# A change to a kernel

A Trainium2 kernel in raw Bass. Each change is traced through the code before it is run; then its result is given, and at the end why.

## The inputs

From the reference program:

~~~python
kernel_name = 'mk_decoder_postln_d1_seqx_r8_73bae4'
~~~

The reference program's inputs, by name, type and shape:

~~~text
x: float32 [8, 56, 128]
ctx_768: float32 [8, 1500, 96]
L0_attn_Wq: float32 [128, 128]
L0_attn_Wk: float32 [128, 128]
L0_attn_Wv: float32 [128, 128]
L0_attn_Wo: float32 [128, 128]
L0_attn_bo: float32 [128]
L0_attn_proj: float32 [16, 32, 8]
L0_xattn_Wq: float32 [128, 1024]
L0_xattn_Wk: float32 [96, 1024]
L0_xattn_Wv: float32 [96, 1024]
L0_xattn_Wo: float32 [1024, 128]
L0_xattn_bo: float32 [128]
L0_ffn_w_gate: int32 [384, 128]
L0_ffn_w_up: int32 [384, 128]
L0_ffn_w_down: int32 [128, 384]
~~~

## The kernel

This version passes the check below. Parts that the changes do not touch are left out, as marked.

~~~python
from contextlib import ExitStack
import concourse.bass as bass
from concourse import mybir
F32 = mybir.dt.float32
F32R = mybir.dt.float32r
I32 = mybir.dt.int32
ALU = mybir.AluOpType
ACT = mybir.ActivationFunctionType
AX = mybir.AxisListType
B, S, D = 8, 56, 128
SLOT = 64
PAIRS = B // 2
H = 16
DK = D // H
M = 32
G = 4
HG = H // G
KVW = HG * DK + HG
SELF_EPS = 1e-6
C, NCTX = 96, 1500
KT, KP = 12, 125
XD = 64
Q = H * S
QH = Q // 2
QT = Q // 128
# ... lines 26 to 28 left out
HID = 384
HC = HID // 128
LN_EPS = 1e-5
SUM_P = 112
MAXES = [(j, c) for c in range(3) for j in range(QT)]
# ... lines 34 to 36 left out
        for u, at in enumerate([(0, 0), (0, 2), (1, 0), (1, 2)]):
            plan[at] = ("transpose", u)
        places = sorted([(t, p) for t in range(2, 10) for p in (1, 3)] + [(t, 2) for t in range(3, 8)])
        for at, what in zip(places, MAXES):
# ... lines 41 to 51 left out
def program(nc, x, ctx_in, sWq, sWk, sWv, sWo, sbo, proj, xWq, xWk, xWv, xWo, xbo, w_gate, w_up, w_down, out):
    with ExitStack() as stack:
# ... lines 54 to 59 left out
        ident = sb("ident", [128, 128])
        block_mask = sb("block_mask", [128, KVW])
        half_norm = sb("half_norm", [128, H])
        minus_half = sb("minus_half", [128, PAIRS])
        wT_self = sb("wT_self", [128, 4, 128])
# ... lines 65 to 67 left out
        wqk = sb("wqk", [128, H, C])
        wvo = sb("wvo", [C, H, D])
        ffn_int = sb("ffn_int", [128, 3, HC, 128], I32)
        ffn_nat = sb("ffn_nat", [128, 3, HC, 128])
        ffnT = sb("ffnT", [128, 3, HC, 128])
        x_sb = sb("x_sb", [128, PAIRS, D])
        half_sq = sb("half_sq", [128, 2, PAIRS, H])
        feat_max = sb("feat_max", [128, 2, PAIRS, H])
        feat_shift = sb("feat_shift", [128, 2, PAIRS, H])
        den = sb("den", [128, PAIRS, G, HG])
        rden = sb("rden", [128, PAIRS, G, HG])
        merged = sb("merged", [128, PAIRS, D])
        mergedT = sb("mergedT", [128, PAIRS, D])
        y1 = sb("y1", [128, PAIRS, D])
        stats1 = sb("stats1", [128, PAIRS, 6])
        mv1 = sb("mv1", [128, PAIRS, 2])
        ve1 = sb("ve1", [128, PAIRS])
        rstd1 = sb("rstd1", [128, PAIRS])
        x1 = sb("x1", [128, PAIRS, D])
        x1b = sb("x1b", [128, PAIRS, D])
        x1T = sb("x1T", [128, 512])
        q_all = sb("q_all", [C, B, Q])
# ... lines 90 to 94 left out
        q_hi = [sb("q_hi0", [C + 1, Q], F32R)]
# ... lines 96 to 108 left out
        def early(name, shape, dt=F32):
# ... lines 110 to 112 left out
        projT = early("projT", [128, 512])
        kq_scaled = early("kq_scaled", [128, 2, 512])
        kq_sq = early("kq_sq", [128, 2, 512])
        v_masked = early("v_masked", [128, PAIRS, 2, G, KVW])
        phi = early("phi", [128, 2, PAIRS, H, M])
        kv = early("kv", [128, PAIRS, G, 2, KVW])
        phiqT = early("phiqT", [128, PAIRS, G, 128])
        wq_nat = early("wq_nat", [128, H * XD])
        wk_nat = early("wk_nat", [C, H * XD])
        wv_nat = early("wv_nat", [C, H * XD])
        wo_nat = early("wo_nat", [128, 8, D])
# ... lines 124 to 126 left out
        xT = early("xT", [128, 512])
# ... lines 128 to 138 left out
        y2 = sb("y2", [128, D])
        x2 = sb("x2", [128, D])
# ... lines 141 to 143 left out
        hidT = sb("hidT", [128, HC, 128])
# ... lines 145 to 149 left out
        PR = range(PAIRS)
        XW = [(n, j) for n in (0, 1) for j in PR]
        AB = [(i, par) for i in range(2) for par in range(2)]
        def xw(n, j):
            return ("xw", (n, j)), "dve"
        def wt(w, i):
# ... lines 156 to 198 stand in the diff
        setup = {"act": sem("act_setup"), "dve": sem("dve_setup"), "pool": sem("pool_setup"), "pe": sem("pe_setup")}
        ORDER = {"act": ACT_SETUP, "dve": DVE_SETUP, "pool": POOL_SETUP, "pe": [n for n, _ in FILLS]}
        COUNT = {e: {n: i + 1 for i, n in enumerate(names)} for e, names in ORDER.items()}
        said = {e: 0 for e in ORDER}
        def done(engine, ins, name):
            assert ORDER[engine][said[engine]] == name, (engine, name, ORDER[engine][said[engine]])
            said[engine] += 1
            ins.then_inc(setup[engine], 1)
        def after(eng, engine, name):
            eng.wait_ge(setup[engine], COUNT[engine][name])
# ... lines 209 to 214 left out
        xvo_landed = sem("xvo_landed")
        ffn_landed = sem("ffn_landed")
# ... lines 217 to 255 left out
        def slots(plan):
            n, number = 0, {}
            for at in sorted(plan):
                number[at] = n
                n += 2 if plan[at][0] == "down" else 1
# ... lines 261 to 277 left out
        def _(sp):
            after(sp, "pool", "x_zero")
            for par in range(2):
                sp.dma_start(x_sb[SLOT * par:SLOT * par + S, :, :],
# ... lines 282 to 291 stand in the diff
            def work(b, par, load):
                if load:
                    wait(sp, cthi_ready, TU * (b + 1))
                    wait(sp, nat_ready, b + 1)
                    src = ctx_in[b + 2].rearrange("(p t) c -> p t c", t=KT)
                    sp.dma_start(ctx_nat[:, par], src).then_inc(ctx_landed[par], 16)
                if not (isinstance(b, int) and b == B - 1):
                    sp.wait_ge(maxrow_ready, b + 2)
                    place_maxima(1 - par)
                sp.wait_ge(u_ready, b + 1)
                sp.dma_start(sums[:], u[C:C + 1, :].rearrange("a (p n) -> a p n", p=SUM_P)).then_inc(sums_landed, 16)
                sp.wait_ge(rsums_ready, b + 1)
                sp.dma_start(rsum_row[0:1, :].rearrange("a (p n) -> a p n", p=SUM_P), rsums[:]).then_inc(rrow_landed, 16)
            sp.wait_ge(maxrow_ready, 1)
            place_maxima(0)
            with sp.Fori(0, 3) as k:
# ... lines 308 to 311 left out
            sp.wait_ge(out_steps, out_step(PAIRS - 1, "x3"))
            for par in range(2):
                sp.dma_start(out.rearrange("(j p) i d -> p i j d", p=2)[par],
                             x3[SLOT * par:SLOT * par + S, :, :]).then_inc(stored, 16)
            sp.wait_ge(stored, 32)
        @block.gpsimd
        def _(pool):
# ... lines 319 to 335 left out
            for hl in range(HG):
                rows = slice(M * hl, M * hl + M)
                after(pool, "pool", ("wide", hl - 1) if hl else "minus_half")
                for g in range(G):
                    last = pool.tensor_copy(proj_wide[rows, g, HG * g + hl, :], proj_sb[rows, g, :])
                done("pool", last, ("wide", hl))
# ... lines 342 to 346 left out
            for par in range(2):
                after(pool, "pool", ("ones", par - 1) if par else ("mask", HG - 1))
                for j in PR:
                    last = pool.memset(v_masked[SLOT * par:SLOT * par + S, j, par, :, HG * DK:], 1.0)
                done("pool", last, ("ones", par))
# ... lines 352 to 355 left out
            after(pool, "pool", "ones_nat0")
            done("pool", pool.memset(ct_hi[0][C:C + 1, :].bitcast(F32), 1.0), "ones0")
            after(pool, "pool", "ones0")
            def split_queries(b, par):
                pool.wait_ge(qhi_ready, b + 1)
                if isinstance(b, int) and b == 0:
                    after(pool, "act", "q0_full1")
                pool.sem_inc(pool_waited, 1)
                pool.tensor_tensor(q_lo[par][:], q_all[:, b, :], q_hi[par][0:C, :].bitcast(F32),
                                   ALU.subtract).then_inc(qlo_ready, 1)
            def split_context(b, par):
                pool.wait_ge(ctx_landed[par], 16 * landing(b, par))
                pool.wait_ge(nathi_ready, b + 1)
# ... lines 369 to 371 left out
            def normalize(b, par):
# ... lines 373 to 377 left out
                pool.tensor_tensor(u_norm[:, :, par, 0:S], u[0:C, :].rearrange("c (h i) -> c h i", h=H),
                                   rsum_all[:].rearrange("c (h i) -> c h i", h=H), ALU.mult).then_inc(unorm_ready, 1)
# ... lines 380 to 403 left out
            with pool.Fori(0, 3) as k:
# ... lines 405 to 411 left out
                rstd(k, 0, "ve")
# ... lines 413 to 415 left out
            rstd(PAIRS - 1, 0, "ve")
            rstd(PAIRS - 1, 1, "ve3")
        @block.scalar
        def _(act):
            act.dma_start(w_self[:, 1, :], sWk).then_inc(wkq_landed, 16)
            act.dma_start(w_self[:, 0, :], sWq).then_inc(wkq_landed, 16)
# ... lines 422 to 451 stand in the diff
                src = bank(("wT", (w, i)))[:, 0:4 * width].rearrange("p (n c) -> p n c", n=4)
                evacuate(dst[:, 4 * i:4 * i + 4, :], ("wT", (w, i)), src)
            def qk_copy(i, par):
                dst = wqk[:, 8 * i:8 * i + 8, :].rearrange("p (n two) c -> p two n c", two=2)[:, par]
                src = bank(("wqk", (i, par)))[:, 0:4 * C].rearrange("p (n c) -> p n c", n=4)
                evacuate(dst, ("wqk", (i, par)), src, scale=float(XD) ** -0.5)
            def vo_copy(i, par):
                dst = wvo[:, 8 * i:8 * i + 8, :].rearrange("p (n two) d -> p two n d", two=2)[:, par]
                src = bank(("wvo", (i, par)))[0:C, :].rearrange("p (n d) -> p n d", n=4)
                evacuate(dst, ("wvo", (i, par)), src)
# ... lines 462 to 469 left out
            def collect(b):
                act.wait_ge(pv_done, KT * (b + 1))
                wait(act, unorm_ready, b)
                act.activation(u[:].rearrange("c (s q) -> c s q", s=2), acc[0:C + 1, :, 0:QH],
                               ACT.Copy).then_inc(u_ready, 1)
            def tanh(pair, slot, at):
                act.wait_ge(mx_filled, slot + 1)
                act.activation(tanh_g[:], mx[at % 2][:, 0:HID], ACT.Tanh, scale=0.5).then_inc(tanh_ready, 1)
            def work(b, par, base, prep, pair, landed):
                plan = ring_plan(prep, pair is not None)
                number = slots(plan)
                for t in range(KT):
# ... lines 482 to 486 left out
                    act.activation(p_full[t % 2][:].rearrange("k (s q) -> k s q", s=2), sc[t % 2][0:KP, :, 0:QH],
                                   ACT.Exp).then_inc(p_ready, 1)
# ... lines 489 to 491 left out
                    act.activation(p_hi[t % 3][:].rearrange("k (s q) -> k s q", s=2), sc[t % 2][0:KP, :, 0:QH],
                                   ACT.Exp).then_inc(phi_ready, 1)
                    for p in range(4):
                        what = plan.get((t, p))
                        if what and what[0] == "gate":
                            tanh(pair, base + number[(t, p)], number[(t, p)])
                    if t == 1 and not (isinstance(b, int) and b == 0):
# ... lines 499 to 505 stand in the diff
            weight_copy("k", 0)
            exp_features(0, 3)
            qk_copy(0, 0)
            exp_features(1, 0)
            qk_copy(0, 1)
            weight_copy("q", 1)
            exp_features(1, 1)
            weight_copy("k", 1)
            weight_copy("v", 0)
            exp_features(1, 2)
            weight_copy("v", 1)
            qk_copy(1, 0)
            exp_features(1, 3)
            context_hi(0, 0, 0, 0)
            qk_copy(1, 1)
            for unit in range(1, TU):
                context_hi(0, 0, unit, unit)
# ... lines 523 to 541 stand in the diff
            sequence_loop(act, work)
            collect(B - 1)
            tanh(PAIRS - 1, LAST_BASE + FINAL.index("gate"), FINAL.index("gate"))
        @block.vector
# ... lines 546 to 551 stand in the diff
            for n, name in enumerate(("kT", "qT")):
                after(dve, "pe", name)
                done("dve", dve.tensor_scalar(kq_scaled[:, n], bank(name), float(DK) ** -0.5, None, ALU.mult), name)
# ... lines 555 to 560 left out
            def feature_max(n, j):
                name = ("xw", (n, j))
                after(dve, "pe", name)
                xw = bank(name).rearrange("p (h m) -> p h m", h=H)
                done("dve", dve.tensor_reduce(feat_max[:, n, j], xw, AX.X, ALU.max), ("fmax", (n, j)))
            def feature_shift(n, j):
                name = ("xw", (n, j))
                xw = bank(name).rearrange("p (h m) -> p h m", h=H)
                after(dve, "dve", ("fmax", (n, j)))
                done("dve", dve.tensor_tensor(feat_shift[:, n, j], half_sq[:, n, j], feat_max[:, n, j], ALU.add),
                     ("shift", (n, j)))
                after(dve, "dve", ("shift", (n, j)))
                done("dve", dve.tensor_tensor(phi[:, n, j], xw,
                                              feat_shift[:, n, j].unsqueeze(2).broadcast_to([128, H, M]),
                                              ALU.subtract), name)
# ... lines 576 to 593 stand in the diff
                add_eps(*XW[i])
                feature_max(*XW[4 + i])
                feature_shift(*XW[4 + i])
            after(dve, "pool", ("mask", HG - 1))
            for j in PR:
                context_lo(0, 0, j, j)
                after(dve, "pe", ("kv", j))
                src = bank(("kv", j))[:, 0:G * 2 * KVW].rearrange("p (n c) -> p n c", c=KVW)
                done("dve", dve.tensor_tensor(kv[:, j].rearrange("p g s c -> p (g s) c"), src,
# ... lines 603 to 609 stand in the diff
                    rows = slice(SLOT * par, SLOT * par + SLOT)
                    done("dve", dve.tensor_scalar(den[rows, j], num[rows, :, par, HG * DK:], float(M) * SELF_EPS, None,
                                                  ALU.add), ("den" if par else "den0", j))
                after(dve, "dve", ("den", j))
                done("dve", dve.reciprocal(rden[:, j], den[:, j]), ("rden", j))
                after(dve, "dve", ("rden", j))
                for par in range(2):
                    rows = slice(SLOT * par, SLOT * par + SLOT)
                    done("dve", dve.tensor_tensor(
                        merged[rows, j].rearrange("p (g h d) -> p g h d", g=G, h=HG),
# ... lines 620 to 653 stand in the diff
            def join_maxima(b, slot):
                dve.wait_ge(mx_freed, slot)
                dve.tensor_reduce(max_neg[:], max_part[:], AX.X, ALU.max, negate=True).then_inc(maxneg_ready, 1)
            def copy_maxima(b, slot, at):
                dve.wait_ge(mx_filled, slot + 1)
                dve.tensor_copy(max_row[:], mx[at % 2][0:QT, 0:128]).then_inc(mx_freed, 1)
# ... lines 660 to 672 left out
            def layer_norm_stats(pair, src, tail):
                dve.bn_stats(stats2[:], src).then_inc(out_steps, 1)
                dve.wait_ge(out_steps, out_step(pair, "stats" + tail))
                dve.sem_inc(dve_waited, 1)
                step(pair, dve.bn_aggr(mv2[:], stats2[:]), "aggr" + tail)
                step(pair, dve.tensor_scalar(ve2[:], mv2[:, 1:2], LN_EPS, None, ALU.add), "ve" + tail)
# ... lines 679 to 704 left out
            def queries_hi(b, par):
                wait(dve, scores_ready, KT * (b - 1))
                dve.tensor_copy(q_hi[par][0:C, :], q_all[:, b, :]).then_inc(qhi_ready, 1)
            def work(b, par, base, prep, pair, landed):
                plan = ring_plan(prep, pair is not None)
                number = slots(plan)
                if prep:
                    if isinstance(b, int):
                        after(dve, "act", ("qk", H - 1))
                    queries_hi(b + 1, 1 - par)
                for t in range(KT):
                    for p in range(4):
# ... lines 717 to 720 left out
                        (kind, what), at = plan[(t, p)], number[(t, p)]
                        if kind == "transpose":
                            context_lo(b + 1, 1 - par, base + at, what)
                        elif kind == "max":
                            chunk_max(base + at, at, *what)
                            if what == MAXES[-1]:
                                join_maxima(b + 1, base + at + 1)
                        elif kind == "maxrow":
                            copy_maxima(b + 1, base + at, at)
                        else:
                            output(kind, pair, base + at, at)
                    if t == 3 and not (isinstance(b, int) and b == 0):
                        reciprocals(b - 1)
                    if t == 7 and pair is not None:
                        finish_norm(pair, x2[:], 1, "x2")
                if pair is not None:
                    finish_norm(pair, x3[:, pair, :], 2, "x3")
            after(dve, "dve", ("q0", 1))
            after(dve, "act", "q0_hi0")
            dve.sem_inc(qhi_ready, 1)
            for n, (j, c) in enumerate(MAXES):
                chunk_max(TU + n, TU + n, j, c)
            join_maxima(0, PREP_SLOTS - 1)
            done("dve", dve.tensor_tensor(x1b[:], x1[:], xbo_sb[:].unsqueeze(1).broadcast_to([128, PAIRS, D]),
                                          ALU.add), "x1b")
# ... lines 746 to 755 left out
        def _(pe):
            def fill(name):
                n = FILL_AT[name]
                if n >= len(banks):
                    before, engine = FILLS[n - len(banks)]
                    after(pe, engine, before)
                return banks[n % len(banks)]
            def mm(dst, lhsT, rhs, start=True, stop=True):
                return pe.matmul(dst, lhsT, rhs, start=start, stop=stop, skip_group_check=True)
            after(pe, "pool", "ident")
            pe.wait_ge(x_landed, 32)
            dst = fill("xT")
            for j in PR:
                last = pe.transpose(dst[:, 128 * j:128 * j + 128], x_sb[:, j], ident[:])
            done("pe", last, "xT")
            def self_weights(name, first):
                dst = fill(name)
                for n in range(2):
                    last = pe.transpose(dst[:, 128 * n:128 * n + 128], w_self[:, first + n], ident[:])
# ... lines 775 to 788 stand in the diff
                after(pe, "dve", "qT" if n else "kT")
                done("pe", mm(fill(("xw", (n, j))), kq_scaled[:, n, 128 * j:128 * j + 128], projT[:]), ("xw", (n, j)))
            def weight_transposes(w, i):
                src = {"q": wq_nat, "k": wk_nat, "v": wv_nat}[w]
                width = D if w == "q" else C
                dst = fill(("wT", (w, i)))
                for n in range(4):
                    cols = slice(128 * (4 * i + n), 128 * (4 * i + n) + 128)
                    last = pe.transpose(dst[:, width * n:width * n + width], src[:, cols], ident[0:width, 0:width])
                done("pe", last, ("wT", (w, i)))
            def head_products(name, i, par, lhs, rhs, lhs_width, width):
                dst = fill((name, (i, par)))
                rows = slice(XD * par, XD * par + XD)
                for n in range(4):
# ... lines 803 to 823 stand in the diff
                ring(slot)
                pe.wait_ge(ctx_landed[par], 16 * landed)
                for n in range(KT // TU):
                    last = pe.transpose(mx[unit % 2][0:C, KP * n:KP * n + KP], ctx_nat[:, par, 3 * unit + n],
                                        ident[0:KP, 0:KP])
                last.then_inc(mx_filled, 1)
            def max_scores(b, par, slot, at, j, c):
# ... lines 831 to 833 left out
                mm(mx[at % 2][:, 0:KC], q_hi[par][0:C, 128 * j:128 * j + 128],
                   ct_hi[par][0:C, KC * c:KC * c + KC]).then_inc(mx_filled, 1)
            def turn_maxima(b, slot, at):
                ring(slot)
                pe.wait_ge(maxneg_ready, b + 1)
                pe.transpose(mx[at % 2][0:QT, 0:128], max_neg[:], ident[:]).then_inc(mx_filled, 1)
            def scores(g, t, par, half):
                dst = sc[t % 2][0:KP, half, 0:QH]
                cols, keys = slice(QH * half, QH * half + QH), slice(t, NCTX, KT)
                keys = slice(KP * t, KP * t + KP)
                mm(dst, ct_hi[par][:, keys], q_hi[par][:, cols], True, False)
                mm(dst, ct_lo[par][:, keys], q_hi[par][0:C, cols], False, False)
                last = mm(dst, ct_hi[par][0:C, keys], q_lo[par][:, cols], False, True)
                if half:
                    last.then_inc(scores_ready, 1)
            def context_sum(t, par, half):
# ... lines 850 to 853 left out
                last = mm(dst, cn_hi[par][:, t], p_lo[t % 3][:, cols], False, t == KT - 1)
                if half:
                    last.then_inc(pv_done, 1)
            def output(what, pair, slot, at):
                ring(slot)
                dst = mx[at % 2]
                if what == "out":
                    pe.wait_ge(unorm_ready, 2 * pair + 2)
                    for h in range(H):
                        last = mm(dst[:, 0:D], u_norm[:, h].rearrange("c p s -> c (p s)"), wvo[:, h], h == 0, h == H - 1)
                if what == "x2T":
                    pe.wait_ge(out_steps, out_step(pair, "x2"))
                    last = pe.transpose(dst[:, 0:128], x2[:], ident[:])
                if what in ("gate", "up"):
                    pe.wait_ge(out_steps, out_step(pair, "x2T"))
                    for c in range(HC):
                        last = mm(dst[:, 128 * c:128 * c + 128], ffnT[:, 0 if what == "gate" else 1, c], x2T[:])
                if what == "down":
                    pe.wait_ge(out_steps, out_step(pair, "hid"))
                    for c in range(HC):
                        last = mm(dst[:, 0:D], hidT[:, c], ffnT[:, 2, c], c == 0, c == HC - 1)
                last.then_inc(mx_filled, 2 if what == "down" else 1)
# ... lines 876 to 922 left out
            def products_vo(i, par):
                head_products("wvo", i, par, wvT, wo_nat, C, D)
            def key_values(j):
                after(pe, "dve", ("eps", (0, j)))
                dst = fill(("kv", j))
                for g in range(G):
                    last = mm(dst[:, 2 * KVW * g:2 * KVW * (g + 1)].rearrange("p (s c) -> p s c", s=2),
                              phi[:, 0, j, HG * g:HG * g + HG, :].rearrange("p h m -> p (h m)"), v_masked[:, j, :, g, :])
                done("pe", last, ("kv", j))
            def turn_phiq(j):
                after(pe, "dve", ("eps", (1, j)))
                dst = fill(("phiqT", j))
                for g in range(G):
                    last = pe.transpose(dst[:, 128 * g:128 * g + 128],
                                        phi[:, 1, j, HG * g:HG * g + HG, :].rearrange("p h m -> p (h m)"), ident[:])
                done("pe", last, ("phiqT", j))
            def numerators(j):
                after(pe, "act", ("phiqT", j))
                after(pe, "dve", ("kv", j))
                dst = fill(("num", j))
                for g in range(G):
                    last = mm(dst[:, 2 * KVW * g:2 * KVW * (g + 1)], phiqT[:, j, g, :],
                              kv[:, j, g].rearrange("p s c -> p (s c)"))
                done("pe", last, ("num", j))
# ... lines 947 to 972 stand in the diff
            transposed_context(1)
            products_qk(1, 1)
            key_values(1)
            key_values(2)
            transposed_context(2)
# ... lines 978 to 1001 stand in the diff
                dst = fill(("q0", i))
# ... lines 1003 to 1010 stand in the diff
            def other_queries(h):
                dst = fill(("qk", h))[0:C, 0:(B - 1) * S].rearrange("c (b s) -> c b s", b=B - 1)
                done("pe", mm(dst, wqk[:, h], others), ("qk", h))
# ... lines 1014 to 1023 stand in the diff
            for t in (KT - 2, KT - 1):
                for half in range(2):
                    sum_step(B - 1, t, 1, half)
# ... lines 1027 to 1031 left out
_OUTS = [((B, S, D), 'float32')]
# ... lines 1033 to 1050 left out
~~~

## The check

Each version is built for the chip and then run in the instruction-level simulator with its race detector on. The run must end, and the outputs must be finite and agree with the reference within bounds. A version can fail by a data race, a semaphore race, a deadlock, NaN or inf, wrong values, a read of memory that it has not written, or a refusal by the build. The simulator fills memory that was never written with NaN and refuses most reads of bytes that still belong to an earlier tile. The race detector takes semaphore waits and drains, with what follows from them, as order. Queue order serves between TensorE's matmuls and transposes, except in the row-tile case below; on another engine it does not order a compute instruction's write after an earlier compute instruction's read, whatever the distance. It also counts as data races, when nothing orders them, two engines on one PSUM bank and 32-partition quadrant, reads included; two matmuls from different row tiles of one tiling mode into one bank and quadrant; and two Pool instructions in which different Q7 cores both read or both write the same 16 partitions, the cores being counted from each operand's start partition. A wait on an engine's compute instruction covers its earlier compute instructions. Most reads of SBUF or PSUM bytes last written under another tensor's name are refused, padding included.

## Change 1, to the kernel above

~~~diff
--- before.py
+++ after.py
@@ -156,43 +156,48 @@
             return ("wT", (w, i)), "act"
         def of_heads(name, i, par):
             return (name, (i, par)), "act"
-        FILLS = ([("xT", "act"), ("wT_kq", "dve"), ("projT", "act"), ("kT", "dve"), ("qT", "dve"), xw(0, 0),
-                  ("wT_vo", "act"), ("v", "act"), ("norm", "dve"), xw(0, 1), wt("q", 0), xw(0, 2), wt("k", 0), xw(0, 3),
-                  of_heads("wqk", 0, 0), xw(1, 0), of_heads("wqk", 0, 1), wt("q", 1), xw(1, 1), wt("k", 1), wt("v", 0),
-                  xw(1, 2), wt("v", 1), of_heads("wqk", 1, 0), xw(1, 3), (("kv", 0), "dve"), of_heads("wqk", 1, 1)]
-                 + [(("kv", j), "dve") for j in PR[1:]]
-                 + [(("phiqT", 0), "act")]
-                 + [f for j in PR[1:] for f in ((("phiqT", j), "act"), (("num", j - 1), "dve"))]
-                 + [(("num", PAIRS - 1), "dve")]
-                 + [f for j, n in zip(PR, AB) for f in ((("wvo", n), "act"), (("mergedT", j), "act"),
-                                                        (("self", j), "dve"))]
-                 + [(("ffnT", i), "act") for i in range(3)]
-                 + [(("x1T", 0), "dve")]
-                 + [(("q0", i), "dve" if i else "act") for i in range(2)]
-                 + [(("x1T", j), "act") for j in PR[1:]]
-                 + [(("qk", h), "act") for h in range(H)])
+        def act_(name, i):
+            return (name, i), "act"
+        def dve_(name, i):
+            return (name, i), "dve"
+        FILLS = ([("xT", "dve"), ("wT_kq", "dve"), ("kT", "dve"), ("projT", "act"), ("qT", "dve"), xw(0, 0),
+                  dve_("norm", 0), xw(0, 1), ("wT_vo", "act"), dve_("norm", 1), ("v", "act"), xw(0, 2), wt("q", 0),
+                  xw(0, 3), wt("k", 0), xw(1, 0), of_heads("wqk", 0, 0), xw(1, 1), of_heads("wqk", 0, 1), wt("q", 1),
+                  xw(1, 2), wt("k", 1), wt("v", 0), xw(1, 3), wt("v", 1), of_heads("wqk", 1, 0),
+                  dve_("kv", 0), of_heads("wqk", 1, 1), dve_("kv", 1), dve_("kv", 2), dve_("kv", 3),
+                  act_("phiqT", 0), act_("phiqT", 1), dve_("num", 0), act_("phiqT", 2), dve_("num", 1),
+                  act_("phiqT", 3), dve_("num", 2), act_("mergedT", 0), dve_("num", 3), dve_("self", 0),
+                  act_("mergedT", 1), of_heads("wvo", 0, 0), dve_("self", 1), act_("mergedT", 2), dve_("x1T", 0),
+                  of_heads("wvo", 0, 1), dve_("self", 2), act_("q0", 0), dve_("q0", 1), act_("mergedT", 3),
+                  of_heads("wvo", 1, 0), dve_("self", 3), of_heads("wvo", 1, 1)]
+                 + [act_("x1T", j) for j in PR[1:]] + [act_("ffnT", i) for i in range(3)]
+                 + [act_("qk", h) for h in range(H)])
         FILL_AT = {name: i for i, (name, _) in enumerate(FILLS)}
-        ACT_SETUP = (["xT", "projT", "square0", "square1", "wT_vo", "v0", "v", ("exp", (0, 0)), ("exp", (0, 1)),
+        ACT_SETUP = (["projT", "square0", "square1", ("exp", (0, 0)), "wT_vo", "v0", "v", ("exp", (0, 1)),
                       ("wT", ("q", 0)), ("exp", (0, 2)), ("wT", ("k", 0)), ("exp", (0, 3)), ("wqk", (0, 0)),
                       ("exp", (1, 0)), ("wqk", (0, 1)), ("wT", ("q", 1)), ("exp", (1, 1)), ("wT", ("k", 1)),
                       ("wT", ("v", 0)), ("exp", (1, 2)), ("wT", ("v", 1)), ("wqk", (1, 0)), ("exp", (1, 3)),
                       ("wqk", (1, 1))]
                      + [("phiqT", j) for j in PR]
-                     + [s for j, n in zip(PR, AB) for s in (("wvo", n), ("mergedT", j))]
-                     + [("ffnT", i) for i in range(3)]
-                     + ["q0_hi0", ("q0", 0), "q0_full1"] + [("x1T", j) for j in PR[1:]]
+                     + [("mergedT", 0), ("mergedT", 1), ("wvo", (0, 0)), ("mergedT", 2), ("wvo", (0, 1)),
+                        "q0_hi0", ("q0", 0), ("mergedT", 3), "q0_full1", ("wvo", (1, 0)), ("wvo", (1, 1))]
+                     + [("x1T", j) for j in PR[1:]] + [("ffnT", i) for i in range(3)]
                      + [("qk", h) for h in range(H)])
-        DVE_SETUP = (["wT_kq", "kT", "qT"] + [("fmax", (0, 0))] + ["norm", "xbias"]
-                     + [("shift", (0, 0)), ("xw", (0, 0))]
-                     + [s for n in XW[1:4] for s in (("fmax", n), ("shift", n), ("xw", n))]
+        def numerator_steps(j):
+            return [("den0", j), ("den", j), ("rden", j), ("num0", j), ("num", j)]
+        def residual_steps(j):
+            return [("self", j), ("stats", j), ("aggr", j)]
+        DVE_SETUP = (["xT", "wT_kq", "kT", "qT"]
+                     + [s for i in range(2) for s in (("fmax", XW[i]), ("norm", i), ("shift", XW[i]), ("xw", XW[i]))]
+                     + ["xbias"]
+                     + [s for n in XW[2:4] for s in (("fmax", n), ("shift", n), ("xw", n))]
                      + [s for i in range(4) for s in (("eps", XW[i]), ("fmax", XW[4 + i]), ("shift", XW[4 + i]),
                                                       ("xw", XW[4 + i]))]
                      + [s for j in PR for s in (("kv", j), ("eps", (1, j)))]
-                     + [s for j in PR for s in (("den0", j), ("den", j), ("rden", j), ("num0", j), ("num", j))]
-                     + [("ffn", i) for i in range(3)]
-                     + [s for j in PR for s in [("self", j), ("stats", j), ("aggr", j)] + (["ve0"] if j == 0 else [])]
-                     + ["ve", ("x1", 0), ("x1T", 0)] + [("x1", j) for j in PR[1:]] + [("q0", 1)]
-                     + ["x1b"])
+                     + numerator_steps(0) + numerator_steps(1) + numerator_steps(2)
+                     + residual_steps(0) + ["ve0"] + numerator_steps(3) + residual_steps(1)
+                     + [("x1", 0), ("x1T", 0)] + residual_steps(2) + [("q0", 1)] + residual_steps(3)
+                     + ["ve"] + [("x1", j) for j in PR[1:]] + [("ffn", i) for i in range(3)] + ["x1b"])
         POOL_SETUP = (["x_zero", "ident0", "ident", "wide_zero", "norm0", "norm1", "norm2", "mask0", "v_zero",
                        "minus_half"] + [("wide", hl) for hl in range(HG)] + [("mask", hl) for hl in range(HG)]
                       + [("ones", 0), ("ones", 1), "unorm_zero", "ones_nat0", "ones0", "rstd0", "rstd", "ones_nat1", "ones1"])
@@ -282,10 +287,15 @@
                              x.rearrange("(j p) i d -> p i j d", p=2)[par]).then_inc(x_landed, 16)
             sp.dma_start(w_self[:, 2, :], sWv).then_inc(wvo_landed, 16)
             sp.dma_start(w_self[:, 3, :], sWo).then_inc(wvo_landed, 16)
+            sp.dma_start(wv_nat[:], xWv).then_inc(xvo_landed, 16)
+            sp.dma_start(wo_nat[:], xWo.rearrange("(n p) d -> p n d", p=128)).then_inc(xvo_landed, 16)
             for dst, bias in ((sbo_sb, sbo), (xbo_sb, xbo)):
                 sp.dma_start(dst[:], bias.rearrange("(a d) -> a d", a=1).broadcast_to([128, D])).then_inc(bias_landed, 16)
             for b in range(2):
                 sp.dma_start(ctx_nat[:, b], ctx_in[b].rearrange("(p t) c -> p t c", t=KT)).then_inc(ctx_landed[b], 16)
+            sp.dma_start(ffn_int[:, 0], w_gate.rearrange("(c p) d -> p c d", p=128)).then_inc(ffn_landed, 16)
+            sp.dma_start(ffn_int[:, 1], w_up.rearrange("(c p) d -> p c d", p=128)).then_inc(ffn_landed, 16)
+            sp.dma_start(ffn_int[:, 2], w_down.rearrange("p (c h) -> p c h", c=HC)).then_inc(ffn_landed, 16)
             def place_maxima(par):
                 sp.dma_start(q_hi[par][C:C + 1, :].rearrange("a (j q) -> a j q", j=QT).bitcast(F32),
                              max_row[:, :].bitcast(F32)).then_inc(maxrow_landed, 16)
@@ -422,30 +432,25 @@
             act.dma_start(proj_sb[:], proj.rearrange("(g h) m d -> (h m) g d", g=G)).then_inc(proj_landed, 16)
             act.dma_start(wq_nat[:], xWq).then_inc(xqk_landed, 16)
             act.dma_start(wk_nat[:], xWk).then_inc(xqk_landed, 16)
-            act.dma_start(wv_nat[:], xWv).then_inc(xvo_landed, 16)
-            act.dma_start(wo_nat[:], xWo.rearrange("(n p) d -> p n d", p=128)).then_inc(xvo_landed, 16)
-            act.dma_start(ffn_int[:, 0], w_gate.rearrange("(c p) d -> p c d", p=128)).then_inc(ffn_landed, 16)
-            act.dma_start(ffn_int[:, 1], w_up.rearrange("(c p) d -> p c d", p=128)).then_inc(ffn_landed, 16)
-            act.dma_start(ffn_int[:, 2], w_down.rearrange("p (c h) -> p c h", c=HC)).then_inc(ffn_landed, 16)
             def evacuate(dst, name, src, step=None, scale=1.0):
                 after(act, "pe", name)
                 done("act", act.activation(dst, src, ACT.Copy, scale=scale), step or name)
             def bank(name):
                 return banks[FILL_AT[name] % len(banks)]
-            evacuate(xT[:], "xT", bank("xT"))
             evacuate(projT[:], "projT", bank("projT"))
             for n, step in enumerate(("kT", "qT")):
                 after(act, "dve", step)
                 done("act", act.activation(kq_sq[:, n], kq_scaled[:, n], ACT.Square), f"square{n}")
+            def exp_features(n, j):
+                after(act, "dve", ("xw", (n, j)))
+                done("act", act.activation(phi[:, n, j], phi[:, n, j], ACT.Exp), ("exp", (n, j)))
+            exp_features(0, 0)
             evacuate(wT_self[:, 2:4], "wT_vo", bank("wT_vo")[:, 0:256].rearrange("p (n d) -> p n d", n=2))
             after(act, "pool", ("ones", 1))
             for par in range(2):
                 rows = slice(SLOT * par, SLOT * par + S)
                 src = bank("v").rearrange("p (j g c) -> p j g c", j=PAIRS, g=G)[rows]
                 evacuate(v_masked[rows, :, par, :, 0:HG * DK], "v", src, "v" if par else "v0")
-            def exp_features(n, j):
-                after(act, "dve", ("xw", (n, j)))
-                done("act", act.activation(phi[:, n, j], phi[:, n, j], ACT.Exp), ("exp", (n, j)))
             def weight_copy(w, i):
                 dst = {"q": wqT, "k": wkT, "v": wvT}[w]
                 width = D if w == "q" else C
@@ -499,7 +504,6 @@
                         collect(b - 1)
                     if t == 4 and prep:
                         context_rows_hi(b + 1, 1 - par, landed)
-            exp_features(0, 0)
             exp_features(0, 1)
             weight_copy("q", 0)
             exp_features(0, 2)
@@ -523,19 +527,26 @@
             for j in PR:
                 evacuate(phiqT[:, j], ("phiqT", j), bank(("phiqT", j)).rearrange("p (g s) -> p g s", g=G))
             context_rows_hi(0, 0, 1)
-            for j, n in zip(PR, AB):
-                vo_copy(*n)
+            def merged_copy(j):
                 evacuate(mergedT[:, j], ("mergedT", j), bank(("mergedT", j))[:, 0:128])
+            merged_copy(0)
+            merged_copy(1)
+            vo_copy(0, 0)
+            merged_copy(2)
+            vo_copy(0, 1)
+            half = [bank(("q0", i))[0:C, :].rearrange("c (h s) -> c h s", s=SLOT)[:, :, 0:S] for i in range(2)]
+            evacuate(q_hi[0][0:C, 0:QH].rearrange("c (h i) -> c h i", i=S), ("q0", 0), half[0], "q0_hi0")
+            evacuate(q_all[:, 0, 0:QH].rearrange("c (h i) -> c h i", i=S), ("q0", 0), half[0])
+            merged_copy(3)
+            after(act, "dve", ("q0", 1))
+            evacuate(q_all[:, 0, QH:].rearrange("c (h i) -> c h i", i=S), ("q0", 1), half[1], "q0_full1")
+            vo_copy(1, 0)
+            vo_copy(1, 1)
+            for j in PR[1:]:
+                evacuate(x1T[:, 128 * j:128 * j + 128], ("x1T", j), bank(("x1T", j))[:, 0:128])
             for i in range(3):
                 src = bank(("ffnT", i))[:, 0:HID].rearrange("p (c n) -> p c n", c=HC)
                 evacuate(ffnT[:, i], ("ffnT", i), src)
-            half = [bank(("q0", i))[0:C, :].rearrange("c (h s) -> c h s", s=SLOT)[:, :, 0:S] for i in range(2)]
-            evacuate(q_hi[0][0:C, 0:QH].rearrange("c (h i) -> c h i", i=S), ("q0", 0), half[0], "q0_hi0")
-            evacuate(q_all[:, 0, 0:QH].rearrange("c (h i) -> c h i", i=S), ("q0", 0), half[0])
-            after(act, "dve", ("q0", 1))
-            evacuate(q_all[:, 0, QH:].rearrange("c (h i) -> c h i", i=S), ("q0", 1), half[1], "q0_full1")
-            for j in PR[1:]:
-                evacuate(x1T[:, 128 * j:128 * j + 128], ("x1T", j), bank(("x1T", j))[:, 0:128])
             for h in range(H):
                 src = bank(("qk", h))[0:C, 0:(B - 1) * S].rearrange("c (b s) -> c b s", b=B - 1)
                 evacuate(q_all[:].rearrange("c b (h i) -> c b h i", h=H)[:, 1:B, h, :], ("qk", h), src)
@@ -546,6 +557,8 @@
         def _(dve):
             def bank(name):
                 return banks[FILL_AT[name] % len(banks)]
+            after(dve, "pe", "xT")
+            done("dve", dve.tensor_copy(xT[:], bank("xT")), "xT")
             after(dve, "pe", "wT_kq")
             done("dve", dve.tensor_copy(wT_self[:, 0:2], bank("wT_kq")[:, 0:256].rearrange("p (n d) -> p n d", n=2)),
                  "wT_kq")
@@ -576,18 +589,19 @@
             def add_eps(n, j):
                 after(dve, "act", ("exp", (n, j)))
                 done("dve", dve.tensor_scalar(phi[:, n, j], phi[:, n, j], SELF_EPS, None, ALU.add), ("eps", (n, j)))
-            feature_max(*XW[0])
-            after(dve, "pe", "norm")
-            done("dve", dve.tensor_copy(half_sq[:], bank("norm")[:, 0:2 * PAIRS * H].rearrange(
-                "p (n j h) -> p n j h", n=2, j=PAIRS)), "norm")
+            for n in range(2):
+                feature_max(*XW[n])
+                after(dve, "pe", ("norm", n))
+                done("dve", dve.tensor_copy(half_sq[:, n], bank(("norm", n))[:, 0:PAIRS * H].rearrange(
+                    "p (j h) -> p j h", j=PAIRS)), ("norm", n))
+                after(dve, "dve", ("norm", n))
+                feature_shift(*XW[n])
             dve.wait_ge(bias_landed, 32)
             dve.wait_ge(x_landed, 32)
             after(dve, "pe", "xT")
             done("dve", dve.tensor_tensor(x_sb[:], x_sb[:], sbo_sb[:].unsqueeze(1).broadcast_to([128, PAIRS, D]),
                                           ALU.add), "xbias")
-            after(dve, "dve", "norm")
-            feature_shift(*XW[0])
-            for n in XW[1:4]:
+            for n in XW[2:4]:
                 feature_max(*n)
                 feature_shift(*n)
             for i in range(4):
@@ -603,7 +617,7 @@
                                               block_mask[:].unsqueeze(1).broadcast_to([128, G * 2, KVW]), ALU.mult),
                      ("kv", j))
                 add_eps(1, j)
-            for j in PR:
+            def self_attention(j):
                 after(dve, "pe", ("num", j))
                 num = bank(("num", j))[:, 0:G * 2 * KVW].rearrange("p (g s c) -> p g s c", g=G, s=2)
                 for par in range(2):
@@ -620,34 +634,41 @@
                         num[rows, :, par, 0:HG * DK].rearrange("p g (h d) -> p g h d", h=HG),
                         rden[rows, j].unsqueeze(3).broadcast_to([SLOT, G, HG, DK]), ALU.mult),
                         ("num" if par else "num0", j))
-            dve.wait_ge(ffn_landed, 48)
-            for i in range(3):
-                done("dve", dve.tensor_scalar(ffn_nat[:, i], ffn_int[:, i], 1.0 / 127.0, None, ALU.mult), ("ffn", i))
-            for j in PR:
+            def residual(j):
                 after(dve, "pe", ("self", j))
                 done("dve", dve.tensor_tensor(y1[:, j], bank(("self", j))[:, 0:D], x_sb[:, j], ALU.add), ("self", j))
                 after(dve, "dve", ("self", j))
                 done("dve", dve.bn_stats(stats1[:, j], y1[:, j]), ("stats", j))
                 after(dve, "dve", ("stats", j))
                 done("dve", dve.bn_aggr(mv1[:, j], stats1[:, j]), ("aggr", j))
-                if j == 0:
-                    after(dve, "dve", ("aggr", 0))
-                    done("dve", dve.tensor_scalar(ve1[:, 0:1], mv1[:, 0:1, 1], LN_EPS, None, ALU.add), "ve0")
-            after(dve, "dve", ("aggr", PAIRS - 1))
-            done("dve", dve.tensor_scalar(ve1[:, 1:], mv1[:, 1:, 1], LN_EPS, None, ALU.add), "ve")
             def layer_norm(j):
                 done("dve", dve.tensor_scalar(x1[:, j], y1[:, j], mv1[:, j, 0:1], rstd1[:, j:j + 1], ALU.subtract,
                                               ALU.mult), ("x1", j))
+            self_attention(0)
+            self_attention(1)
+            self_attention(2)
+            residual(0)
+            after(dve, "dve", ("aggr", 0))
+            done("dve", dve.tensor_scalar(ve1[:, 0:1], mv1[:, 0:1, 1], LN_EPS, None, ALU.add), "ve0")
+            self_attention(3)
+            residual(1)
             after(dve, "pool", "rstd0")
             layer_norm(0)
             after(dve, "pe", ("x1T", 0))
             done("dve", dve.tensor_copy(x1T[:, 0:128], bank(("x1T", 0))[:, 0:128]), ("x1T", 0))
+            residual(2)
+            after(dve, "pe", ("q0", 1))
+            done("dve", dve.tensor_copy(q_hi[0][0:C, QH:].rearrange("c (h i) -> c h i", i=S),
+                                        bank(("q0", 1))[0:C, :].rearrange("c (h s) -> c h s", s=SLOT)[:, :, 0:S]), ("q0", 1))
+            residual(3)
+            after(dve, "dve", ("aggr", PAIRS - 1))
+            done("dve", dve.tensor_scalar(ve1[:, 1:], mv1[:, 1:, 1], LN_EPS, None, ALU.add), "ve")
             after(dve, "pool", "rstd")
             for j in PR[1:]:
                 layer_norm(j)
-            after(dve, "pe", ("q0", 1))
-            done("dve", dve.tensor_copy(q_hi[0][0:C, QH:].rearrange("c (h i) -> c h i", i=S),
-                                        bank(("q0", 1))[0:C, :].rearrange("c (h s) -> c h s", s=SLOT)[:, :, 0:S]), ("q0", 1))
+            dve.wait_ge(ffn_landed, 48)
+            for i in range(3):
+                done("dve", dve.tensor_scalar(ffn_nat[:, i], ffn_int[:, i], 1.0 / 127.0, None, ALU.mult), ("ffn", i))
             def chunk_max(slot, at, j, c):
                 dve.wait_ge(mx_filled, slot + 1)
                 dve.tensor_reduce(max_part[:, j, c:c + 1], mx[at % 2][:, 0:KC], AX.X, ALU.max).then_inc(mx_freed, 1)
@@ -775,14 +796,14 @@
                 done("pe", last, name)
             pe.wait_ge(wkq_landed, 32)
             self_weights("wT_kq", 0)
+            after(pe, "dve", "xT")
+            after(pe, "dve", "wT_kq")
+            done("pe", mm(fill("kT"), wT_self[:, 1], xT[:]), "kT")
             after(pe, "pool", ("wide", HG - 1))
             dst = fill("projT")
             for g in range(G):
                 last = pe.transpose(dst[:, 128 * g:128 * g + 128], proj_wide[:, g].rearrange("p h d -> p (h d)"), ident[:])
             done("pe", last, "projT")
-            after(pe, "act", "xT")
-            after(pe, "dve", "wT_kq")
-            done("pe", mm(fill("kT"), wT_self[:, 1], xT[:]), "kT")
             done("pe", mm(fill("qT"), wT_self[:, 0], xT[:]), "qT")
             def random_features(n, j):
                 after(pe, "act", "projT")
@@ -803,21 +824,24 @@
                     last = mm(dst[0:lhs_width, width * n:width * n + width], lhs[rows, 4 * i + n, :],
                               rhs[rows, 4 * i + n, :])
                 done("pe", last, (name, (i, par)))
-            random_features(*XW[0])
+            def half_norms(n):
+                after(pe, "pool", "norm2")
+                after(pe, "act", f"square{n}")
+                dst = fill(("norm", n))
+                for j in PR:
+                    last = mm(dst[:, j * H:j * H + H], kq_sq[:, n, 128 * j:128 * j + 128], half_norm[:])
+                done("pe", last, ("norm", n))
+            random_features(0, 0)
+            half_norms(0)
+            random_features(0, 1)
             pe.wait_ge(wvo_landed, 32)
             self_weights("wT_vo", 2)
+            half_norms(1)
             after(pe, "act", "wT_vo")
             dst = fill("v")
             for j in PR:
                 last = mm(dst[:, 128 * j:128 * j + 128], xT[:, 128 * j:128 * j + 128], wT_self[:, 2])
             done("pe", last, "v")
-            after(pe, "pool", "norm2")
-            dst = fill("norm")
-            for n, j in XW:
-                after(pe, "act", f"square{n}")
-                at = (n * PAIRS + j) * H
-                last = mm(dst[:, at:at + H], kq_sq[:, n, 128 * j:128 * j + 128], half_norm[:])
-            done("pe", last, "norm")
             def ring(slot):
                 wait(pe, mx_freed, slot - 1)
             def context_transposes(b, par, slot, unit, landed):
@@ -947,26 +971,31 @@
             def x1_transpose(j):
                 after(pe, "dve", ("x1", j))
                 done("pe", pe.transpose(fill(("x1T", j))[:, 0:128], x1[:, j], ident[:]), ("x1T", j))
-            random_features(0, 1)
+            def turn_merged(j):
+                after(pe, "dve", ("num", j))
+                done("pe", pe.transpose(fill(("mergedT", j))[:, 0:128], merged[:, j], ident[:]), ("mergedT", j))
+            def project(j):
+                after(pe, "act", ("mergedT", j))
+                done("pe", mm(fill(("self", j))[:, 0:D], mergedT[:, j], wT_self[:, 3]), ("self", j))
+            random_features(0, 2)
             pe.wait_ge(xqk_landed, 32)
             weight_transposes("q", 0)
-            random_features(0, 2)
+            random_features(0, 3)
             weight_transposes("k", 0)
-            random_features(0, 3)
+            random_features(1, 0)
             after(pe, "act", ("wT", ("k", 0)))
             products_qk(0, 0)
-            random_features(1, 0)
+            random_features(1, 1)
             products_qk(0, 1)
             weight_transposes("q", 1)
-            random_features(1, 1)
+            random_features(1, 2)
             weight_transposes("k", 1)
             pe.wait_ge(xvo_landed, 32)
             weight_transposes("v", 0)
-            random_features(1, 2)
+            random_features(1, 3)
             weight_transposes("v", 1)
             after(pe, "act", ("wT", ("k", 1)))
             products_qk(1, 0)
-            random_features(1, 3)
             transposed_context(0)
             after(pe, "act", "v")
             key_values(0)
@@ -978,24 +1007,23 @@
             key_values(3)
             transposed_context(3)
             turn_phiq(0)
-            for j in PR[1:]:
-                turn_phiq(j)
-                numerators(j - 1)
-            numerators(PAIRS - 1)
+            turn_phiq(1)
+            numerators(0)
+            turn_phiq(2)
+            numerators(1)
+            turn_phiq(3)
+            numerators(2)
+            turn_merged(0)
+            numerators(3)
+            project(0)
+            turn_merged(1)
             after(pe, "act", ("wT", ("v", 1)))
-            for j, n in zip(PR, AB):
-                products_vo(*n)
-                after(pe, "dve", ("num", j))
-                done("pe", pe.transpose(fill(("mergedT", j))[:, 0:128], merged[:, j], ident[:]), ("mergedT", j))
-                after(pe, "act", ("mergedT", j))
-                done("pe", mm(fill(("self", j))[:, 0:D], mergedT[:, j], wT_self[:, 3]), ("self", j))
-            for i in range(3):
-                after(pe, "dve", ("ffn", i))
-                dst = fill(("ffnT", i))
-                for c in range(HC):
-                    last = pe.transpose(dst[:, 128 * c:128 * c + 128], ffn_nat[:, i, c], ident[:])
-                done("pe", last, ("ffnT", i))
+            products_vo(0, 0)
+            project(1)
+            turn_merged(2)
             x1_transpose(0)
+            products_vo(0, 1)
+            project(2)
             after(pe, "dve", ("x1T", 0))
             after(pe, "act", ("wqk", AB[-1]))
             for i in range(2):
@@ -1003,8 +1031,18 @@
                 for h in range(8):
                     last = mm(dst[0:C, SLOT * h:SLOT * h + SLOT], wqk[:, 8 * i + h], x1T[:, 0:SLOT])
                 done("pe", last, ("q0", i))
+            turn_merged(3)
+            products_vo(1, 0)
+            project(3)
+            products_vo(1, 1)
             for j in PR[1:]:
                 x1_transpose(j)
+            for i in range(3):
+                after(pe, "dve", ("ffn", i))
+                dst = fill(("ffnT", i))
+                for c in range(HC):
+                    last = pe.transpose(dst[:, 128 * c:128 * c + 128], ffn_nat[:, i, c], ident[:])
+                done("pe", last, ("ffnT", i))
             after(pe, "act", ("x1T", PAIRS - 1))
             after(pe, "pool", "ones0")
             others = x1T[:].rearrange("p (b s) -> p b s", b=B)[:, 1:B, 0:S]
@@ -1014,10 +1052,12 @@
             late = 3
             for n, (j, c) in enumerate(MAXES):
                 max_scores(0, 0, TU + n, TU + n, j, c)
-                if n < H - late:
-                    other_queries(n)
+                early = H - late
+                for h in range(early * n // len(MAXES), early * (n + 1) // len(MAXES)):
+                    other_queries(h)
+            other_queries(H - late)
             turn_maxima(0, PREP_SLOTS - 1, PREP_SLOTS - 1)
-            for h in range(H - late, H):
+            for h in range(H - late + 1, H):
                 other_queries(h)
             after(pe, "act", ("qk", H - 1))
             sequence_loop(pe, work)
~~~

### Trace

1. Hunks in order.
 - FILLS, ACT_SETUP and DVE_SETUP are reordered. "xT" moves to the DVE and "norm" splits into ("norm", 0) and ("norm", 1). The bank rotation `FILL_AT % len(banks)` shifts throughout.
 - The SP queue takes the xWv, xWo and ffn loads, and the ACT queue loses them.
 - ACT: the xT copy is removed, exp(0,0) moves before wT_vo, and merged, vo, q0, x1T and ffnT copies are reordered.
 - DVE: it copies xT, splits the half_sq copy, interleaves self_attention and residual, and moves the ffn scaling late.
 - PE: kT comes before projT, half_norms are split, the tail is reordered, and the qk products are spread among the maxima.

2. Do the engine orders match their name lists, since `done` asserts?
 - PE issues xT, wT_kq, kT, projT, qT, xw00, norm0, xw01, wT_vo, norm1, v, xw02, and so on. The tail is phiq0, phiq1, num0, phiq2, num1, phiq3, num2, mergedT0, num3, self0, mergedT1, wvo00, self1, mergedT2, x1T0, wvo01, self2, q0 0, q0 1, mergedT3, wvo10, self3, wvo11, x1T1..3, ffnT0..2, qk. That is FILLS.
 - ACT's tail is mergedT0, mergedT1, wvo00, mergedT2, wvo01, q0_hi0, (q0,0), mergedT3, q0_full1, wvo10, wvo11, x1T1..3, ffnT, qk. It matches.
 - DVE's numerator and residual steps match, with ve0 after aggr0 and "ve" after aggr3. No assertion fires.

3. Numbering of FILLS: xT 0, projT 3, xw00 5, norm0 6, wT_vo 8, norm1 9, v 10, kv0 26, kv3 30, phiq0 31, num0 33, num3 39, self0 40, x1T0 45, wvo01 46, self2 47, (q0,0) 48, (q0,1) 49, mergedT3 50, wvo10 51, self3 52, wvo11 53, x1T1..3 54..56, ffnT 57..59, qk from 60. `len(banks)` is in left-out lines. PSUM has 8 banks, and the two mx tiles are used by transposed_context while the fills run, so six is likely; later steps check other sizes too.

4. Deadlock at the front? norm0 needs square0, which needs dve kT; PE issued kT before. exp(0,0) needs dve xw00, hence norm0, which PE issues before wT_vo. ACT's wT_vo then follows, and PE's v waits on it. norm1 needs square1, which precedes exp(0,0) on ACT. No cycle.

5. Deadlock at the tail? self3 needs act mergedT3. ACT reaches it after (q0,0), which needs PE's q0 0, which needs dve x1T0. DVE reaches x1T0 after residual(1), whose self1 (fill 43) precedes x1T0 (45) on PE. residual(2) needs self2, issued before q0. residual(3) needs self3, and mergedT3 precedes `after(act, "dve", ("q0", 1))` on ACT. No cycle. The new qk loop has early = 13 over 21 maxima, so it covers h 0..12, then 13, then 14 and 15: each head once.

6. New operands: the DVE copying xT from PSUM to SBUF is legal. half_sq[:, n] is read by feature_shift only after ("norm", n): norm0 is waited on before XW[0], and norm1 before XW[4] onward. v reads xT after PE already waited on `after(pe, "dve", "xT")`. The loads of wv_nat and wo_nat keep `xvo_landed` 32, and ffn keeps 48. wT_self 2:4 is evacuated before mergedT on ACT, which project waits for. All ordered by printed lines.

7. Bank release: each fill waits for one name on one engine. Does any bank have two readers on different engines? Yes, (q0,1). DVE reads it in `dve.tensor_copy(q_hi[0][0:C, QH:]...bank(("q0", 1))`. ACT reads it afterwards:
 `after(act, "dve", ("q0", 1))`
 `evacuate(q_all[:, 0, QH:]..., ("q0", 1), half[1], "q0_full1")`.
 FILLS lists `dve_("q0", 1)`, so the next fill of that bank waits only for the DVE, the earlier of the two readers. Is ACT's read covered some other way?

8. With six banks, fill 49 is in bank 1, and the next user is fill 55, x1T(2), by `pe.transpose(fill(("x1T", j))[:, 0:128], x1[:, j], ident[:])`. PE's waits on ACT up to there:
 - fill 50 waits on act mergedT2;
 - self3 waits on act mergedT3, which precedes q0_full1 on ACT;
 - fill 52 waits on wvo01, earlier still;
 - fill 53 waits on dve self2;
 - fill 54 waits on act (q0,0), also earlier.
 Fill 55 adds dve (q0,1). x1_transpose(2) waits on dve ("x1", 2).

9. Does x1(2) imply q0_full1 through another engine? x1(2) follows pool "rstd", which follows "ve", which follows aggr3 and self3, whose ACT ancestor is mergedT3, issued before q0_full1. DVE's printed waits between (q0,1) and x1(2) name only PE self3 and pool rstd. The left-out Pool lines before "rstd" are not visible; the printed wait on q0_full1 is in split_queries, which belongs to the sequence work. The first printed ACT wait that would cover q0_full1 is fill 57's, on wvo10, after x1T(2).

10. Did the old order close this? There, ACT did q0_full1 and then the x1T copies. The fills after (q0,1) were x1T1, x1T2, x1T3, qk0, qk1, qk2, so with six banks the reuse was qk2, behind `after(pe, "act", ("x1T", PAIRS - 1))`, which covers q0_full1. The new order puts mergedT3, wvo10, self3, wvo11 and x1T1 between, so the reuse comes before that wait.

11. Does another bank count escape? With 5 the reuse is x1T1 (54), with 7 x1T3 (56): no wait on q0_full1 in either. With 8 it is ffnT0 (57), whose fill would wait on (q0,1) and whose data waits on dve "ffn"; again nothing on ACT past (q0,0) and mergedT3. The gap remains for each of these.

12. Consequence: a TensorE write and a ScalarE read of the same bank in overlapping quadrants (q0 rows 0..95, x1T all 128) with no order between. The PSUM page of the Trainium skill has any two engines on one bank and quadrant collide, so semaphores must guard by bank. The long DVE and Pool chain makes real overlap unlikely, but timing is no order for the detector.

13. Weighing: lists, cycles and new operands close. The unordered pair is ACT's q0_full1 read of bank (q0,1) against PE's x1T(2) write. Values would probably still be right, so the forecast is a reported data race, with remaining doubt only in unseen Pool lines.

Verdict before the run: it fails with a data race (chance of passing: 10 in 100).

### Result

The version failed with a data race.

~~~text
PsumBankConflict: PSUM bank conflict (core 0): PE WRITE(sc0) and the earlier Activation READ(sc0) both use PSUM bank 1, partitions 0-31, and nothing orders them: the earlier instruction is Activation instruction #47 and engine PE is only synchronized with Activation instructions through #46.
Prior Instruction I-402 : ACT Activation wait:S[pe_setup]>=50 out=[dt.float32@q_all_set+448:[[7168, 96], [1, 448]]] in=[dt.float32@sc0_set+512:[[1024, 96], [64, 8], [1, 56]], 0, 1, 0] func=ActivationFunctionType.Copy  update:S[act_setup]++1
Current Instruction I-2041 :  PE Matmult wait:S[dve_setup]>=76 out=[dt.float32@sc0_set+512:[[1024, 128], [1, 128]]] in=[dt.float32@ident_set:[[128, 128], [1, 128]], dt.float32@x1_set+256:[[512, 128], [1, 128]]] start_tensor_calc=True stop_tensor_calc=True is_transpose=True tile_size=(128, 128) tile_position=(0, 0)  update:S[pe_setup]++1
~~~

## Trying a fix

Steps 7 to 10 found this. Prior I-402 is the "q0_full1" read of bank 1 (fill 49, Activation instruction #47); current I-2041 is `x1_transpose(2)` (fill 55), PE being synchronized only through #46. The write needs a wait on "q0_full1".

~~~diff
--- before.py
+++ after.py
@@ -1036,4 +1036,5 @@
             project(3)
             products_vo(1, 1)
+            after(pe, "act", "q0_full1")
             for j in PR[1:]:
                 x1_transpose(j)
~~~

The wait puts ScalarE's read of bank 1 before `x1_transpose(2)`. ACT reaches "q0_full1" needing only fills that PE has issued by then and the DVE copy of ("q0", 1), so no cycle appears, and no count changes. Every other printed bank has readers on one engine only. The remaining risk is a hidden fault: `early` tensors such as `wo_nat` are now read later, and what shares their bytes is left out. A pass is likely. Chance of passing: 80 in 100.

The patched version passed the check.

The run confirms that the ordered read cures the fault and that the check finds no second one; the version was not run on a chip. The forecast's "Every other printed bank" holds only for FILLS: the printed `tanh` on ACT and `chunk_max` on the DVE both read the `mx` banks, and part of how those banks are released is left out. The wait also holds `x1_transpose(1)`, which reuses another bank, and stands outside the release table, so another reordering could expose the bank again.

## Why change 1 failed

The deciding rule, in the PSUM page of the Trainium skill, is that two engines on one bank and quadrant need an order; some wait before the reuse has to cover each reader. Before the change, the wait for the last `x1T` copy on ACT gave it. A chip is exposed too: if the two overlap, that raises `PSUM_COLLISION` and can corrupt the read.

The trace in hindsight. The forecast was right, by the reported cause. Steps 7 and 8 decided it: the two readers of ("q0", 1), the single DVE wait, and fill 55 as the reuse. Both hold on a recount, as does the old order in step 10. One slip is the "only" in step 9: the DVE also waits there on its own steps, as in `after(dve, "dve", ("aggr", PAIRS - 1))`, but those waits bring no order with ACT.

Step 3's six banks was a guess, since `len(banks)` is left out. The transpose's release wait for ("q0", 1), `dve_setup>=76`, confirms it. Step 9 left open whether unseen Pool lines before "rstd" order ACT's copy; "only synchronized with Activation instructions through #46" settles that they do not. Whether the two overlap in time on a chip stays open.

To carry over. When fills of a rotating set of PSUM banks are reordered, recount which later fill reuses each bank, and for a bank with readers on two engines check that the release wait, or another wait before the reuse, covers every reader, directly or through the order between the readers.
